# A change to a kernel

A Trainium2 kernel in raw Bass. Each change is traced through the code before it is run; then its result is given, and at the end why.

## The inputs

From the reference program:

~~~python
kernel_name = 'mk_flamingo_gated_d2_seqx_r8_1b9f37'
~~~

The reference program's inputs, by name, type and shape:

~~~text
x: float32 [16, 128, 256]
ctx_1024: float32 [16, 128, 128]
mask_BxS2_bf1: bool [16, 128]
g_xattn: float32 [2]
g_ffn: float32 [2]
L0_xattn_Wq: float32 [256, 2048]
L0_xattn_Wk: float32 [128, 2048]
L0_xattn_Wv: float32 [128, 2048]
L0_xattn_Wo: float32 [2048, 256]
L0_xattn_gq: float32 [128]
L0_xattn_gk: float32 [128]
L0_ffn_gate_W_packed: int32 [2048, 128]
L0_ffn_gate_scales: float32 [2048, 8]
L0_ffn_up_W_packed: int32 [2048, 128]
L0_ffn_up_scales: float32 [2048, 8]
L0_ffn_down_W_packed: int32 [256, 1024]
L0_ffn_down_scales: float32 [256, 64]
L1_xattn_Wq: float32 [256, 2048]
L1_xattn_Wk: float32 [128, 1024]
L1_xattn_Wv: float32 [128, 1024]
L1_xattn_Wo: float32 [2048, 256]
L1_ffn_W_router: float32 [8, 256]
L1_ffn_W_sgate: float32 [1, 256]
L1_ffn_Ws_gate_up: float32 [256, 1408]
L1_ffn_Ws_down: float32 [704, 256]
L1_ffn_We_gate_up: float32 [8, 256, 352]
L1_ffn_We_down: float32 [8, 176, 256]
~~~

## The kernel

This version passes the check below. Parts that the changes do not touch are left out, as marked.

~~~python
from contextlib import ExitStack
import concourse.bass as bass
from concourse import mybir
F32 = mybir.dt.float32
F32R = mybir.dt.float32r
I32 = mybir.dt.int32
U8 = mybir.dt.uint8
F8 = mybir.dt.float8e3
ALU = mybir.AluOpType
ACT = mybir.ActivationFunctionType
AX = mybir.AxisListType
P = 128
B = 16
D = 256
KD = D // P
H = 16
GB = 4
G = B // GB
N = GB * P
QH = 4
NQ = H // QH
EPS = 1e-5
MASKED = -float(2 ** 100)
SKV = 8
# ... lines 25 to 28 left out
def f32(ap):
    return ap.bitcast(F32)
class Core:
    def __init__(self, nc, ctx):
        self.nc, self.ctx = nc, ctx
        self.x = self.sb("x_sb", [P, B, D])
        self.ident = self.sb("ident", [P, P])
        self.gates = self.sb("gates", [P, 4])
        self.half = self.sb("half", [P, 16])
        self.bn, self.mv, self.rstd = self.sb("bn", [P, GB, 6]), self.sb("mv", [P, 7, GB]), self.sb("rstd", [P, GB])
        self.bank = [ctx.enter_context(nc.psum_tensor(f"bank{i}", [P, N], F32)) for i in range(8)]
        self.sems = []
        self.x_loaded = self.sem("x_loaded_first"), self.sem("x_loaded_rest")
    def sem(self, name):
        self.sems.append(self.nc.alloc_semaphore(name))
        return self.sems[-1]
# ... lines 45 to 48 left out
    def sb(self, name, shape, dt=F32):
        return self.ctx.enter_context(self.nc.sbuf_tensor(name, shape, dt))
# ... lines 51 to 58 left out
class TokenNorm:
    def __init__(self, nc, core, name, tiles=None):
        self.nc, self.core = nc, core
        self.bn, self.mv, self.rstd = tiles or (core.bn, core.mv, core.rstd)
        self.stats_ready, self.halves_ready, self.moments_ready, self.rstd_ready = self.sems = [
            core.sem(f"{n}_{name}") for n in ("stats_ready", "halves_ready", "moments_ready", "rstd_ready")]
    def statistics(self, dve, m):
        for b in range(GB):
            self.batch_statistics(m, b)
        self.moments(dve, m)
# ... lines 69 to 83 left out
    def root(self, pool, m):
        pool.wait_ge(self.moments_ready, m + 1)
        self.nc.gpsimd.tensor_tensor(self.rstd[:, :], self.mv[:, 1, :], self.core.half[:, 0:GB], ALU.pow).then_inc(self.rstd_ready, 1)
# ... lines 87 to 92 left out
        last = self.nc.vector.tensor_scalar(xn[:, b, :], flat(self.core.x[:, bass.ds(m * GB + b, 1), :]), self.mv[:, 0, b:b + 1],
                                            self.rstd[:, b:b + 1], ALU.subtract, ALU.mult)
# ... lines 95 to 98 left out
def flat(ap):
    return ap.rearrange("p a b -> p (a b)")
class EarlyWeights:
    def __init__(self, nc, core, offset, a):
        def at(name, shape, first):
            return nc.alloc_sbuf_tensor_at(name, shape, F32, offset=offset + 4 * first)
        self.v, self.k, self.o = at("v_early", [P, SKV * P], 0), at("k_early", [P, SKV * P], SKV * P), at("o_early", [P, H, D], 2 * SKV * P)
        self.ctx = at("ctx_early", [P, B, P], 2 * SKV * P + H * D)
        self.loaded = {n: core.sem(f"{n}_early_loaded") for n in "vkoc"}
        self.a = a
    def load(self, sp):
        a = self.a
        sp.dma_start(self.v[:, :], a["L1_xattn_Wv"]).then_inc(self.loaded["v"], 16)
# ... lines 112 to 222 stand in the diff
        Q0 C0 Rp1 T1 Q1 Kr2 S3 Qv0 Kr3 Sm2 Ch0 KN0 QT0 Cl0 Th1 Qv1 KH0 Qq0 W2 EX2 Sm3 QTc0 Tl1 Q2 R2 Qr0 EX3 C1
        Rp2 Qq1 QT1 Qv2 Q3 Ch1 R3 Qr1 T2 QTc1 Cl1 Qv3 Qq2 Qr2 KT0 Th2 KH1 Tl2 CT0 KTc0 W3 KH2 KT1 Rp3 QT2 C2 Qq3
        KH3 LNA0 KTc1 E0 QTc2 Ch2 E1 T3 KT2 Th3 KTc2 KT3 KTc3 Qp0 Qp1 Qp2 Cl2 QT3 Tl3 QTc3 LNB0 C3 Qr3 Ch3
        CT1 Cl3 Qp3 CN0 S4 Sm4"""
    only = {"LNA": 2, "LNB": 2, "X": 3, "CT": 2, "CN": NQ - 1, "E": NQ}
    order = []
    for word in text.split():
# ... lines 230 to 233 left out
def second_order():
    early = {(0, 0): "LA0", (0, 1): "LA1", (0, 2): "PL0", (0, 3): "E0 E1", (1, 0): "NA0", (1, 1): "NA1", (1, 2): "LB0", (1, 3): "LB1", (2, 0): "LB2",
# ... lines 236 to 240 left out
                 (1, 3): "NB2 NB3", (2, 0): "NX0 NX1", (2, 1): "RT0 RL0", (2, 2): "RS0", (2, 3): "RQ0"}
    final = """
        T0 Th0 Tl0 W0 EX1 S2 R1 Rp1 Sm2 C0 Ch0 Cl0 EA2 RQ1
# ... lines 244 to 249 stand in the diff
        if k + i // GB < G * NQ:
            order.extend((group, name, i % GB, j + 1) for name in names.split())
    def project(i, k):
        group, j = divmod(k - 1, NQ)
        if k < G * NQ:
            order.extend((group, name, i, j) for name in ("Q", "Qc"))
    def beside(words, g, routed):
        for word in words.split():
            name, i = word[:-1], int(word[-1])
            if name in ROUTE:
                if routed >= 0:
                    order.append((routed + 1, name, i, NQ - 1))
            elif name in NEXT:
                if g + 1 < G:
# ... lines 264 to 276 stand in the diff
    for k in range(G * NQ - 1):
        g, q = divmod(k, NQ)
        routed = g - 1 if q else g - 2
        for i in range(GB):
# ... lines 281 to 288 left out
            heads("Sm", i + 2, k)
            heads("C Ch Cl", i, k)
            beside(" ".join(w for w in behind.get((q, i), "").split() if w[:-1] != "SC"), g, routed)
# ... lines 292 to 297 stand in the diff
            order.append((G - 1, name, i, NQ - 1))
        elif name in ("SH", "XF", "WB", "E"):
            order.append((G - 1, name, i, NQ))
        else:
            heads(name, i, G * NQ - 1)
    return order
ROUTE = ("SR", "NA", "NM", "NB", "NX", "RT", "RL", "RS", "RQ", "RK", "PL", "SC")
# ... lines 305 to 310 stand in the diff
    def each(j, *names):
        return [(name, i, j) for i in range(4) for name in names]
    pre = NQ - 1
# ... lines 314 to 324 left out
    last = [s for j in range(1, NQ) for s in quad_order(j)
            if s[0] not in NEXT and not (j == NQ - 1 and s[0] in PROJ) and s[2] < NQ]
    last += [("LNF", 0, NQ)] + each(NQ, "W") + [("E", 0, NQ), ("E", 1, NQ)]
    return {"start": start, "first": first, "body": body, "last": last}
def with_weights(order, behind):
    out = []
    for name, i, j in order:
        out.append((name, i, j))
# ... lines 333 to 339 stand in the diff
        def sb(name, shape, dt=F32):
            return ctx.enter_context(nc.sbuf_tensor(f"{name}_a{L}", shape, dt))
        def pair(name, shape):
            return [sb(f"{name}_{p}", shape, F32R) for p in ("hi", "lo")]
        sems = {}
        def sem(name):
            if name not in sems:
                sems[name] = core.sem(f"{name}_a{L}")
            return sems[name]
# ... lines 349 to 354 left out
        ctx_raw = sb("ctx_raw", [P, GB, P])
# ... lines 356 to 360 left out
        if L == 0:
            q_tok = sb("q_tok", [P, 2, QH * P])
            q_sq = sb("q_sq", [P, 2, QH * P])
            k_raw = sb("k_raw", [P, GB, QH * P])
# ... lines 365 to 378 left out
        root = float(P) ** -0.5
        def out_of(b):
            return out_bank[b // 2][:, b % 2 * D:(b % 2 + 1) * D]
        def quads(g, j):
            return g * NQ + j
        def nth(per, m, i):
            return m * per + (i + 1)
        def round_of(name, g, j):
            if name in PROJ:
                return quads(g, j + 1)
            if name in NEXT:
                return g + 1
            if name in ROUTE:
# ... lines 392 to 398 stand in the diff
        filled = {n: sem(f"{n.lower()}_filled") for n in per if n not in ROUTE and n != "XF" and (L == 0 or n not in WEIGHTS)}
        released = {"X": sem("x_split"), "CT": sem("ct_split"), "K": sem("k_copied"), "KT": sem("kt_copied"),
                    "Q": sem("q_tok_copied" if L == 0 else "q_copied"), "QT": sem("q_copied")}
        if L == 0:
# ... lines 403 to 405 left out
            for part, order in orders.items():
                ring = [s for s in order if s[0] in RING]
                shift = len(ring) % 2 if part == "start" else 0
                rings[part] = ring, {s: (n + shift) % 2 for n, s in enumerate(ring)}
# ... lines 410 to 415 stand in the diff
        def walk(emit):
            if L == 0:
                for s in orders["start"]:
# ... lines 419 to 429 left out
        def bank_of(part, g, name, i, j):
# ... lines 431 to 433 left out
            return proj_bank[flat_ring.index((g, *fill)) % 2] if (g, *fill) in flat_ring else None
        @block.sync
        def _(sp):
# ... lines 437 to 442 stand in the diff
                    return slice(t * QH * P, (t + 1) * QH * P)
                def tokens(m):
                    own = slice(m * GB, (m + 1) * GB)
                    sp.dma_start(core.x[:, own, :], a["x"][own].rearrange("b s d -> s b d")).then_inc(core.x_loaded[m > 0], 16)
                def keys_of(t):
                    sp.dma_start(w["k_raw"][:, columns(t)], a["L0_xattn_Wk"][:, columns(t)]).then_inc(sem(f"wk_loaded{t}"), 16)
                def queries_of(t):
                    sp.dma_start(w["q_raw"][:, :, columns(t)], a["L0_xattn_Wq"].rearrange("(k p) n -> p k n", p=P)[:, :, columns(t)]).then_inc(sem(f"wq_loaded{t}"), 16)
# ... lines 451 to 457 left out
                sp.dma_start(w["v_raw"][:, :], a["L0_xattn_Wv"]).then_inc(sem("wv_loaded"), 16)
                sp.dma_start(w["o_raw"][:, :, :], a["L0_xattn_Wo"].rearrange("(h d) e -> d h e", d=P)).then_inc(sem("wo_loaded"), 16)
                for t in range(2, NQ):
                    keys_of(t)
                    queries_of(t)
                for m in range(1, G):
                    tokens(m)
# ... lines 465 to 470 stand in the diff
                sp.wait_ge(sem("cn_ready"), g)
                load(g)
            sp.wait_ge(filled["Q"], 4 * G * NQ)
# ... lines 474 to 478 left out
        def _(pe):
            def bank_free(part, g, step):
# ... lines 481 to 490 left out
                if at >= 2:
                    before, gb = ring, g
                elif part == "first":
                    before, gb = rings["start"][0], -1
                else:
                    before, gb = rings["body"][0], g - 1
# ... lines 497 to 499 left out
            def step(part, g, name, i, j):
# ... lines 501 to 503 left out
                if name in ROUTE:
                    router.tensor_step(pe, name, m, i, bank if name in RING else None)
                    return
# ... lines 507 to 512 stand in the diff
                    for b in range(GB):
                        last = nc.tensor.transpose(bank[:, b * P:(b + 1) * P], xn[:, b, i * P:(i + 1) * P], core.ident[:, :])
                elif name == "VT":
# ... lines 516 to 518 left out
                        last = nc.tensor.transpose(bank[:, a_ * P:(a_ + 1) * P], w["v_raw"][:, (4 * i + a_) * P:(4 * i + a_ + 1) * P], core.ident[:, :])
# ... lines 520 to 524 left out
                        last = nc.tensor.matmul(bank[:, h % 2 * D:(h % 2 + 1) * D], w["v_t"][:, h, :], w["o_raw"][:, h, :], start=True, stop=True)
# ... lines 526 to 532 left out
                elif name == "K":
                    if i % 2 == 0:
                        pe.wait_ge(sem("ct_split"), nth(2, g + (j + 1) // NQ, i // 2))
# ... lines 536 to 539 left out
                    last = three_pass(nc, bank[:, :], [c[:, i, :] for c in ct], [k[:, cols] for k in w["k"]], True, True)
                elif name == "Q":
                    if i == 0:
# ... lines 543 to 548 stand in the diff
                        last = three_pass(nc, bank[:, :], [a[:, k, i * P:(i + 1) * P] for a in xt], [a[:, k, cols] for a in w["q"]],
                                          k == 0, k == KD - 1)
                    for k in range(KD if L == 1 else 0):
# ... lines 552 to 557 left out
                elif name == "QT":
                    pe.wait_ge(sem("q_tok_copied"), nth(4, m, i))
                    for h in range(QH):
                        last = nc.tensor.transpose(bank[:, h * P:(h + 1) * P], q_tok[:, i % 2, h * P:(h + 1) * P], core.ident[:, :])
                elif name == "S":
                    if i == 0:
# ... lines 564 to 569 stand in the diff
                        keys = w["ctx_t"][:, bass.ds(batch * P, P)]
                    for h in range(QH):
                        last = nc.tensor.matmul(bank[:, h * P:(h + 1) * P], q[:, j % 2, h, i * P:(i + 1) * P],
# ... lines 573 to 611 left out
                last.then_inc(filled[name], 1)
# ... lines 613 to 615 left out
        def _(act):
            def step(part, g, name, i, j):
                m = round_of(name, g, j)
                fill = DRAINED.get(name, name)
# ... lines 620 to 625 stand in the diff
                    act.wait_ge(sem("s_filled"), 4 * G * NQ)
                    gate_up.weights_hi(act, i)
                if name in ("X", "CT", "KTc", "Qc", "QTc", "VTc", "VOc"):
                    act.wait_ge(filled[fill], nth(per[fill], m, i))
                if name == "X":
                    nc.scalar.activation(xt[0][:, i, :], bank[:, :], ACT.Copy).then_inc(sem("x_hi_ready"), 1)
                elif name == "CT":
                    nc.scalar.activation(flat(ct[0][:, 2 * i:2 * i + 2, :]), bank[:, 0:2 * P], ACT.Copy).then_inc(sem("ct_hi_ready"), 1)
                elif name == "WK":
                    act.wait_ge(sem(f"wk_loaded{i}"), 16)
                    cols = slice(i * QH * P, (i + 1) * QH * P)
                    nc.scalar.activation(w["k"][0][:, cols], w["k_raw"][:, cols], ACT.Copy).then_inc(sem("wk_hi"), 1)
                elif name == "WQ":
                    act.wait_ge(sem(f"wq_loaded{i}"), 16)
                    cols = slice(i * QH * P, (i + 1) * QH * P)
                    nc.scalar.activation(w["q"][0][:, :, cols], w["q_raw"][:, :, cols], ACT.Copy).then_inc(sem("wq_hi"), 1)
                elif name == "VTc":
                    nc.scalar.activation(flat(w["v_t"][:, 4 * i:4 * i + 4, :]), bank[:, :], ACT.Copy).then_inc(sem("vt_copied"), 1)
                elif name == "VOc":
                    nc.scalar.activation(flat(w["vo"][0][:, 2 * i:2 * i + 2, :]), bank[:, :], ACT.Copy).then_inc(sem("vo_hi"), 1)
# ... lines 646 to 664 left out
                elif name in ("EX", "EA"):
                    act.wait_ge(sem("bias_ready"), nth(4, m, i))
                    for h in range(QH) if L == 0 else range(1) if name == "EA" else range(1, QH):
                        scale = q_r[:, j % 2, i, h:h + 1] if L == 0 else root
                        last = nc.scalar.activation(probs[:, i % 2, h, :], s_bank[i % 2][:, h * P:(h + 1) * P] if L == 0 else scores[:, i % 2, h, :], ACT.Exp,
                                                    bias=nbias[:, i % 2, h:h + 1], scale=scale, accum_out=den[:, i % 2, h:h + 1])
                    if name == "EX":
                        last.then_inc(sem("exp_done"), 1)
                elif name == "Th":
                    act.wait_ge(sem("t_filled"), nth(4, m, i))
                    nc.scalar.activation(pt[0][:, :], t_bank[:, :], ACT.Copy).then_inc(sem("pt_hi_ready"), 1)
                elif name == "Ch":
                    act.wait_ge(sem("c_filled"), nth(4, m, i))
                    nc.scalar.activation(flat(pc[0][:, j % 2, i, :, :]), c_bank[:, :], ACT.Copy).then_inc(sem("pc_hi_ready"), 1)
                elif name == "CN":
# ... lines 680 to 685 left out
                    nc.scalar.activation(flat(cn[0][:, :, :]), flat(src[:, :, :]), ACT.Copy).then_inc(sem("cn_hi_ready"), 1)
# ... lines 687 to 689 left out
        def _(dve):
            def step(part, g, name, i, j):
                m = round_of(name, g, j)
                fill = DRAINED.get(name, name)
# ... lines 694 to 699 stand in the diff
                    gate_up.weights_lo(dve, i)
                elif name == "LNF":
                    norm_after.statistics(dve, 0)
                elif name == "LNA":
                    if L == 0:
                        dve.wait_ge(core.x_loaded[part != "start"], 16 if part == "start" else 16 * (G - 1))
                    norm.statistics(dve, m)
                elif name == "LNB":
                    norm.normalise(dve, m, xn, sem("xn_ready"))
# ... lines 709 to 712 left out
                elif name == "LB":
                    norm.normalise_batch(dve, m, i, xn, sem("xn_ready"))
                elif name == "X":
                    dve.wait_ge(sem("x_hi_ready"), nth(2, m, i))
                    nc.vector.tensor_tensor(xt[1][:, i, :], bank[:, :], f32(xt[0][:, i, :]), ALU.subtract).then_inc(sem("x_split"), 1)
                elif name == "CT":
                    dve.wait_ge(sem("ct_hi_ready"), nth(2, m, i))
                    hi, lo = (flat(c[:, 2 * i:2 * i + 2, :]) for c in ct)
# ... lines 721 to 729 left out
                elif name == "VOc":
                    dve.wait_ge(sem("vo_hi"), i + 1)
                    hi, lo = (flat(v[:, 2 * i:2 * i + 2, :]) for v in w["vo"])
# ... lines 733 to 768 left out
                            last = nc.vector.tensor_tensor_reduce(scores[:, i % 2, h, :], s_bank[i % 2][:, h * P:(h + 1) * P], w["bias"][:, batch * P:(batch + 1) * P],
                                                                  1.0, -3.0e38, ALU.add, ALU.max, nmax[:, i % 2, h:h + 1])
# ... lines 771 to 785 left out
                elif name == "Cl":
                    dve.wait_ge(sem("pc_hi_ready"), nth(4, m, i))
                    hi, lo = (flat(c[:, j % 2, i, :, :]) for c in pc)
                    nc.vector.tensor_tensor(lo, c_bank[:, :], f32(hi), ALU.subtract).then_inc(sem("pc_ready"), 1)
                elif name == "CM":
                    dve.wait_ge(sem("ctx_loaded"), m * 16 + 16)
                    mask = w["mask_col"][:, bass.ds(m * GB, GB)].unsqueeze(2).to_broadcast([P, GB, P])
                    nc.vector.tensor_tensor(cm[:, :, :], ctx_raw[:, :, :], mask, ALU.mult).then_inc(sem("ctx_masked"), 1)
                elif name == "CN":
                    dve.wait_ge(sem("cn_hi_ready"), m + 1)
                    src = ctx_raw if L == 0 else cm
                    nc.vector.tensor_tensor(flat(cn[1][:, :, :]), flat(src[:, :, :]), f32(flat(cn[0][:, :, :])),
                                            ALU.subtract).then_inc(sem("cn_ready"), 1)
                elif name == "E":
                    dve.wait_ge(sem("w_done"), g * H + (H if L == 0 or g < G - 1 else H - QH + 2 * i + 2))
# ... lines 801 to 803 left out
                    nc.vector.scalar_tensor_tensor(out=here, in0=out_bank[i][:, :], scalar=core.gates[:, L:L + 1], in1=here,
                                                   op0=ALU.mult, op1=ALU.add).then_inc(sem("out_read"), 1)
# ... lines 806 to 809 left out
        @block.gpsimd
        def _(pool):
# ... lines 812 to 817 stand in the diff
                elif name in ("LNA", "LM"):
                    norm.root(pool, m)
                elif name == "Rp":
                    pool.wait_ge(sem("rden_ready"), nth(4, m, i))
                    scale = rden[:, i % 2, :].unsqueeze(2).to_broadcast([P, QH, P])
                    nc.gpsimd.tensor_tensor(probs[:, i % 2, :, :], probs[:, i % 2, :, :], scale, ALU.mult).then_inc(sem("probs_scaled"), 1)
# ... lines 824 to 827 left out
                elif name == "KH":
# ... lines 829 to 831 left out
                    nc.gpsimd.tensor_tensor(keys, keys, scale, ALU.mult).then_inc(sem("kh_ready"), 1)
                elif name == "WK" and i >= 2:
                    pool.wait_ge(sem("wk_hi"), i + 1)
                    cols = slice(i * QH * P, (i + 1) * QH * P)
                    nc.gpsimd.tensor_tensor(w["k"][1][:, cols], w["k_raw"][:, cols], f32(w["k"][0][:, cols]), ALU.subtract).then_inc(sem("wk_split"), 1)
# ... lines 837 to 855 left out
def flamingo(nc, a, out):
    with ExitStack() as whole:
        core = Core(nc, whole)
        early, packed = None, None
        shared_space = (nc.sbuf_base + 31) // 32 * 32
        for layer in range(2):
            gate_up = None
            norm, router = TokenNorm(nc, core, f"a{layer}"), None
            if layer == 0:
                norm_ffn = TokenNorm(nc, core, "f0")
            else:
                whole.enter_context(nc.sbuf_tensor("router_space", [P, ROUTER_SPACE // 4], F32))
                router = Router(nc, core, a, shared_space)
            home = (nc.sbuf_base + 31) // 32 * 32
            with ExitStack() as ctx:
                def pair(name, shape):
                    return [ctx.enter_context(nc.sbuf_tensor(f"{name}_{p}{layer}", shape, F32R)) for p in ("hi", "lo")]
                def sb(name, shape, dt=F32):
                    return ctx.enter_context(nc.sbuf_tensor(f"{name}{layer}", shape, dt))
# ... lines 875 to 882 left out
                else:
                    w = {"vo": pair("wvo", [P, H, D])}
                    gate_up = SharedFront(nc, core, router)
                    w["q"], w["xt"] = pair("wq", [P, KD, H * P]), pair("xt_a", [P, KD, N])
                    w["ctx_t"] = sb("ctx_t", [P, B * P])
                    w["bias"] = sb("bias", [P, B * P])
# ... lines 889 to 902 stand in the diff
                early = EarlyWeights(nc, core, shared_space, a)
                feed_forward(nc, core, early, norm_ffn, packed)
                core.recycle_semaphores(list(early.loaded.values()))
class PackedWeights:
# ... lines 907 to 909 left out
    def __init__(self, nc, core, a, offset):
        self.nc, self.a = nc, a
        def at(name, shape, dt=F32):
            tile = nc.alloc_sbuf_tensor_at(f"{name}_dq", shape, dt, offset=self.end)
            self.end += 4 * int(shape[1] if len(shape) == 2 else shape[1] * shape[2] * shape[3])
            return tile
        self.end = offset
        self.words = at("words", [P, NF0 // P, 3, P], I32)
        self.scale_raw = at("scale_raw", [P, 3 * P])
        self.scale = at("scale", [P, NF0 // P, 3, 8])
        self.loaded = core.sem("packed_loaded")
    def load(self, sp):
        a = self.a
        def rows(v):
            return v.rearrange("(t p) c -> p t c", p=P)
        for m, name in enumerate(("gate", "up")):
            sp.dma_start(self.words[:, :, m, :], rows(a[f"L0_ffn_{name}_W_packed"])).then_inc(self.loaded, 16)
            sp.dma_start(self.scale_raw[:, m * P:(m + 1) * P].rearrange("p (t c) -> p t c", c=8), rows(a[f"L0_ffn_{name}_scales"])).then_inc(self.loaded, 16)
        for e in range(KD):
            sp.dma_start(self.words[:, :, 2, e * (P // 2):(e + 1) * (P // 2)],
                         a["L0_ffn_down_W_packed"][e * P:(e + 1) * P].rearrange("p (t c) -> p t c", c=P // 2)).then_inc(self.loaded, 16)
        sp.dma_start(self.scale_raw[:, 2 * P:3 * P].rearrange("p (e c) -> p e c", e=KD),
                     a["L0_ffn_down_scales"].rearrange("(e p) c -> p e c", p=P)).then_inc(self.loaded, 16)
    LOADS = 7
class SharedFront:
    def __init__(self, nc, core, router):
        self.nc, self.core, self.router = nc, core, router
        offset = (nc.sbuf_base + 31) // 32 * 32
        def at(name, shape, *kinds):
            tiles = [nc.alloc_sbuf_tensor_at(f"{name}_{view}", shape, dt, offset=self.end) for view, dt in kinds]
            self.end += 4 * shape[1] * shape[2]
            return tiles
        self.end = offset
        self.ws_raw, ws_lo = at("ws", [P, KD, 2 * I_SH], ("raw", F32), ("lo", F32R))
        self.we_raw, self.we_lo = at("we", [P, KD, 2 * E * I_MOE], ("raw", F32), ("lo", F32R))
        self.ws = at("ws", [P, KD, 2 * I_SH], ("hi", F32R)) + [ws_lo]
        self.xt_space = self.end
        self.xt = at("xt", [P, G, KD * N], ("hi", F32R)) + at("xt", [P, G, KD * N], ("lo", F32R))
        self.loaded, self.ws_hi, self.ws_split = core.sem("gate_up_loaded"), core.sem("ws_hi"), core.sem("ws_split")
        self.filled, self.x_hi_ready, self.released = core.sem("x_filled_f1"), core.sem("x_hi_ready_f1"), core.sem("x_released_f1")
    def load(self, dma, a):
        shared = a["L1_ffn_Ws_gate_up"].rearrange("(k c) n -> c k n", c=P)
        for half in range(2):
            dma.dma_start(self.ws_raw[:, :, half * FULL:(half + 1) * FULL], shared[:, :, half * I_SH:half * I_SH + FULL]).then_inc(self.loaded, 16)
            dma.dma_start(self.ws_raw[:, :, 2 * FULL + half * REST:2 * FULL + (half + 1) * REST],
                          shared[:, :, half * I_SH + FULL:(half + 1) * I_SH]).then_inc(self.loaded, 16)
        for k in range(KD):
            dma.dma_start(self.we_raw[:, k, :].rearrange("p (e n) -> p e n", e=E),
                          a["L1_ffn_We_gate_up"][:, k * P:(k + 1) * P, :].rearrange("e c n -> c e n")).then_inc(self.loaded, 16)
# ... lines 959 to 982 left out
def feed_forward(nc, core, early, norm, packed):
    NT = NF0 // P
    LAG = 2
    with ExitStack() as ctx:
        def sb(name, shape, dt=F32):
            return ctx.enter_context(nc.sbuf_tensor(f"{name}_f0", shape, dt))
        def pair(name, shape):
            return [sb(f"{name}_{p}", shape, F32R) for p in ("hi", "lo")]
        sems = {}
        def sem(name):
            if name not in sems:
                sems[name] = core.sem(f"{name}_f0")
            return sems[name]
# ... lines 996 to 1032 left out
        orders = {"start": start, "body": group_order(True, True), "last": group_order(True, False)}
        per = {"X": 2, "DG": NT, "DD": NT}
        filled = {n: sem(f"{n.lower()}_filled") for n in per}
        released = {n: sem(f"{n.lower()}_released") for n in filled}
        rings = {}
        for part, order in orders.items():
# ... lines 1039 to 1055 left out
        with nc.Block() as block:
            @block.sync
            def _(sp):
                sp.wait_ge(sem("value_ready"), 2 * NT)
                early.load(sp)
            @block.tensor
            def _(pe):
                def bank_free(part, g, step):
                    ring, slots = rings[part]
                    k = ring.index(step)
                    if k >= 2 or part != "start":
                        before, gb = (ring, g) if k >= 2 else (rings["body"][0], g - 1)
# ... lines 1068 to 1115 left out
            def _(act):
# ... lines 1117 to 1142 left out
            def _(dve):
# ... lines 1144 to 1147 left out
                def step(part, g, name, i, groups):
# ... lines 1149 to 1176 left out
                    elif name == "DG":
                        dve.wait_ge(sem("dg_hi_ready"), i + 1)
                        hi, lo = (v[:, :, :, i * P:(i + 1) * P] for v in gu)
# ... lines 1180 to 1223 left out
DUP = 64
# ... lines 1225 to 1231 left out
        self.nc, self.core, self.a, self.end = nc, core, a, offset
# ... lines 1233 to 1239 left out
        def sem(name):
            return core.sem(f"{name}_r")
        self.pay_space = offset
        self.pay = at("pay", [P, B, PAY])
        self.before, self.ones = at("before", [P, P], F32R), at("ones", [P, P], F32R)
# ... lines 1245 to 1257 left out
        self.norm = TokenNorm(nc, core, "f1", (at("bn", [P, GB, 6]), at("mv", [P, 7, GB]), at("rstd", [P, GB])))
# ... lines 1259 to 1263 left out
        self.loaded, self.normed = sem("loaded"), sem("normed")
        self.filled = {n: sem(f"{n.lower()}_filled") for n in ("SR", "NX", "RT", "RK")}
        self.released = {n: sem(f"{n.lower()}_released") for n in ("SR", "NX", "RT", "RK")}
# ... lines 1267 to 1271 left out
    def load(self, sp):
        sp.dma_start(self.raw[0:1, :], self.a["L1_ffn_W_sgate"]).then_inc(self.loaded, 16)
        sp.dma_start(self.raw[1:NF, :], self.a["L1_ffn_W_router"]).then_inc(self.loaded, 16)
# ... lines 1275 to 1311 left out
    def scalar_step(self, act, name, m, i, bank):
        nc = self.nc
        if name == "SR":
            act.wait_ge(self.filled["SR"], 1)
            nc.scalar.activation(flat(self.weights[:, :, :]), bank[:, 0:KD * NF], ACT.Copy).then_inc(self.released["SR"], 1)
        elif name == "NX":
            act.wait_ge(self.filled["NX"], 2 * m + i + 1)
            if m and i == 0:
                act.wait_ge(self.filled["RT"], m)
            nc.scalar.activation(self.tokens[:, i, :], bank[:, :], ACT.Copy).then_inc(self.released["NX"], 1)
        elif name == "RL":
            act.wait_ge(self.shifted_ready, m + 1)
            nc.scalar.activation(flat(self.expd[:, :, :]), flat(self.shifted[:, :, :]), ACT.Exp).then_inc(self.exp_ready, 1)
# ... lines 1325 to 1392 left out
        nc, before, tri, base = self.nc, self.before, self.tri, self.base
# ... lines 1394 to 1421 left out
    def sem(name):
        if name not in sems:
            sems[name] = core.sem(f"{name}_f1")
        return sems[name]
# ... lines 1426 to 1509 left out
    order = steps("NA 3 0", "NA 3 1", "NA 3 2", "NA 3 3", "NM 3")
# ... lines 1511 to 1523 left out
    filled = {"X": gate_up.filled, "XT": sem("xt_filled"), **router.filled}
# ... lines 1525 to 1872 left out
    def _(pool):
        for step in order:
            name, arg = step[0], step[1:]
            if name in ROUTE:
                router.gpsimd_step(pool, *routing(step))
            elif name == "DN":
                j, = arg
                pool.wait_ge(sem("dest_ready"), j + 1)
                pool.wait_ge(sem("y_ready"), j + 1)
                router.scatter(y_sb[:, j % 3, :], dest[:, j:j + 1], rows_out[:, :], sem(f"y_sent{j % 3}"))
# ... lines 1883 to 1903 left out
~~~

## The check

Each version is built for the chip and then run in the instruction-level simulator with its race detector on. The run must end, and the outputs must be finite and agree with the reference within bounds. A version can fail by a data race, a semaphore race, a deadlock, NaN or inf, wrong values, a read of memory that it has not written, or a refusal by the build. The simulator fills memory that was never written with NaN and refuses most reads of bytes that still belong to an earlier tile. The race detector takes semaphore waits and drains, with what follows from them, as order. Queue order serves between TensorE's matmuls and transposes, except in the row-tile case below; on another engine it does not order a compute instruction's write after an earlier compute instruction's read, whatever the distance. It also counts as data races, when nothing orders them, two engines on one PSUM bank and 32-partition quadrant, reads included; two matmuls from different row tiles of one tiling mode into one bank and quadrant; and two Pool instructions in which different Q7 cores both read or both write the same 16 partitions, the cores being counted from each operand's start partition. A wait on an engine's compute instruction covers its earlier compute instructions. Most reads of SBUF or PSUM bytes last written under another tensor's name are refused, padding included.

## Change 1, to the kernel above

~~~diff
--- before.py
+++ after.py
@@ -112,111 +112,102 @@
         sp.dma_start(self.k[:, :], a["L1_xattn_Wk"]).then_inc(self.loaded["k"], 16)
         sp.dma_start(self.ctx[:, :, :], a["ctx_1024"].rearrange("b s c -> s b c")).then_inc(self.loaded["c"], 16)
         sp.dma_start(self.o[:, :, :], a["L1_xattn_Wo"].rearrange("(h d) e -> d h e", d=P)).then_inc(self.loaded["o"], 16)
-def prepare_second(nc, core, Wq, w, a, early, norm):
-    kv, rep = SKV, H // SKV
-    nq_t, nk_t, nv_t = KD * H // 4, kv // 4, kv // 4
-    with ExitStack() as ctx:
+class SecondWeights:
+    PER = {"UV": SKV // 4, "UK": SKV // 4, "UC": G, "UQ": H // 2, "UO": H // 2, "UM": H // 2}
+    RELEASED = {"UO": "products_split", "UM": "products_split"}
+    def __init__(self, nc, core, a, w, early, ctx):
         def sb(name, shape, dt=F32):
             return ctx.enter_context(nc.sbuf_tensor(f"{name}_p1", shape, dt))
         def sem(name):
             return core.sem(f"{name}_p1")
-        q_raw = sb("q_raw", [P, KD, H * P])
-        k_raw, v_raw, o_raw, ctx_raw = early.k, early.v, early.o, early.ctx
-        v_t = sb("v_t", [P, kv, P])
-        loaded_q = [sem(f"loaded_q{k}") for k in range(KD)]
-        loaded_k, loaded_v, loaded_o = (early.loaded[n] for n in "kvo")
-        filled, hi_done, drained, split_done = (sem(n) for n in ("bank_filled", "hi_done", "transposes_drained", "split_done"))
-        q_t = sb("q_t", [P, H, KD, P])
-        k_t = sb("k_t", [P, kv, P])
-        maskrow, maskcol8 = sb("maskrow", [P, B * P], U8), sb("maskcol8", [P, B], U8)
-        loaded_c, loaded_m = early.loaded["c"], sem("loaded_m")
-        units = [("v_t", i) for i in range(nv_t)] + [("k_t", i) for i in range(nk_t)]
-        units += [("ctx", i) for i in range(G)] + [("vo", i) for i in range(H // 2)]
-        units += [("q_t", i) for i in range(nq_t)] + [("m", i) for i in range(KD * H // 4)]
-        def is_product(n):
-            return units[n][0] in ("vo", "m")
-        def before(n):
-            return sum(is_product(k) == is_product(n) for k in range(n))
-        with nc.Block() as block:
-            @block.sync
-            def _(sp):
-                for k in range(KD):
-                    sp.dma_start(q_raw[:, k, :], Wq[k * P:(k + 1) * P]).then_inc(loaded_q[k], 16)
-                sp.dma_start(maskrow[:, :], a["mask_BxS2_bf1"].rearrange("b s -> (b s)").partition_broadcast(P)).then_inc(loaded_m, 16)
-                with nc.allow_non_contiguous_dma("2 KB of mask, transposed"):
-                    sp.dma_start(maskcol8[:, :], a["mask_BxS2_bf1"].rearrange("b s -> s b")).then_inc(loaded_m, 16)
-            @block.gpsimd
-            def _(pool):
-                norm.root(pool, 0)
-            @block.tensor
-            def _(pe):
-                for n, (kind, i) in enumerate(units):
-                    out = core.bank[n % 8]
-                    if n >= 8:
-                        pe.wait_ge(split_done if is_product(n - 8) else drained, before(n - 8) + 1)
-                    if kind == "v_t":
-                        pe.wait_ge(loaded_v, 16)
-                        for a in range(4):
-                            last = nc.tensor.transpose(out[:, a * P:(a + 1) * P], v_raw[:, (4 * i + a) * P:(4 * i + a + 1) * P], core.ident[:, :])
-                    elif kind == "q_t":
-                        for s in loaded_q:
-                            pe.wait_ge(s, 16)
-                        for a in range(4):
-                            h, k = divmod(4 * i + a, KD)
-                            last = nc.tensor.transpose(out[:, a * P:(a + 1) * P], q_raw[:, k, h * P:(h + 1) * P], core.ident[:, :])
-                    elif kind == "k_t":
-                        pe.wait_ge(loaded_k, 16)
-                        for a in range(4):
-                            last = nc.tensor.transpose(out[:, a * P:(a + 1) * P], k_raw[:, (4 * i + a) * P:(4 * i + a + 1) * P], core.ident[:, :])
-                    elif kind == "ctx":
-                        pe.wait_ge(loaded_c, 16)
-                        for a in range(4):
-                            last = nc.tensor.transpose(out[:, a * P:(a + 1) * P], ctx_raw[:, 4 * i + a, :], core.ident[:, :])
-                    elif kind == "vo":
-                        if i == 0:
-                            pe.wait_ge(loaded_o, 16)
-                            pe.wait_ge(drained, nv_t)
-                        for a in range(2):
-                            h = 2 * i + a
-                            last = nc.tensor.matmul(out[:, a * D:(a + 1) * D], v_t[:, h // rep, :], o_raw[:, h, :], start=True, stop=True)
-                    else:
-                        pe.wait_ge(drained, nv_t + nk_t + G + i + 1)
-                        for a in range(4):
-                            h, k = divmod(4 * i + a, KD)
-                            last = nc.tensor.matmul(out[:, a * P:(a + 1) * P], q_t[:, h, k, :], k_t[:, h // rep, :], start=True, stop=True)
-                    last.then_inc(filled, 1)
-            def target(kind, i, part):
-                if kind == "vo":
-                    return flat(w["vo"][part][:, 2 * i:2 * i + 2, :])
-                return w["q"][part].rearrange("p k (h c) -> p h k c", c=P)[:, 2 * i:2 * i + 2, :, :]
-            def bank_view(n, kind):
-                return core.bank[n % 8][:, :].rearrange("p (h k c) -> p h k c", h=2, k=KD) if kind == "m" else core.bank[n % 8][:, :]
-            @block.scalar
-            def _(act):
-                for n, (kind, i) in enumerate(units):
-                    act.wait_ge(filled, n + 1)
-                    if kind == "v_t":
-                        nc.scalar.activation(flat(v_t[:, 4 * i:4 * i + 4, :]), core.bank[n % 8][:, :], ACT.Copy).then_inc(drained, 1)
-                    elif kind == "q_t":
-                        nc.scalar.activation(q_t[:, 2 * i:2 * i + 2, :, :].rearrange("p h k c -> p (h k c)"), core.bank[n % 8][:, :], ACT.Copy).then_inc(drained, 1)
-                    elif kind == "ctx":
-                        nc.scalar.activation(w["ctx_t"][:, i * N:(i + 1) * N], core.bank[n % 8][:, :], ACT.Copy).then_inc(drained, 1)
-                    elif kind == "k_t":
-                        nc.scalar.activation(flat(k_t[:, 4 * i:4 * i + 4, :]), core.bank[n % 8][:, :], ACT.Copy).then_inc(drained, 1)
-                    else:
-                        nc.scalar.activation(target(kind, i, 0), bank_view(n, kind), ACT.Copy).then_inc(hi_done, 1)
-            @block.vector
-            def _(dve):
-                norm.statistics(dve, 0)
-                dve.wait_ge(loaded_m, 32)
-                nc.vector.tensor_scalar(w["bias"][:, :], maskrow[:, :], 1.0, -MASKED, ALU.subtract, ALU.mult)
-                nc.vector.tensor_copy(w["mask_col"][:, :], maskcol8[:, :])
-                for n, (kind, i) in enumerate(units):
-                    if not is_product(n):
-                        continue
-                    dve.wait_ge(hi_done, before(n) + 1)
-                    nc.vector.tensor_tensor(target(kind, i, 1), bank_view(n, kind), f32(target(kind, i, 0)),
-                                            ALU.subtract).then_inc(split_done, 1)
+        self.nc, self.core, self.a, self.w, self.early = nc, core, a, w, early
+        self.q_raw = sb("q_raw", [P, KD, H * P])
+        self.v_t = sb("v_t", [P, SKV, P])
+        self.q_t = sb("q_t", [P, H, KD, P])
+        self.k_t = sb("k_t", [P, SKV, P])
+        self.maskrow, self.maskcol8 = sb("maskrow", [P, B * P], U8), sb("maskcol8", [P, B], U8)
+        self.loaded_q, self.loaded_m = sem("loaded_q"), sem("loaded_m")
+        self.filled, self.products_hi, self.products_split, self.copied = (sem(n) for n in ("unit_filled", "products_hi", "products_split", "transposes_copied"))
+    def place(self, order):
+        self.units = [(name, i) for _, name, i, _ in order if name in self.PER]
+        self.count = {}
+        for unit in self.units:
+            kind = unit[0] in self.RELEASED
+            self.count[unit] = 1 + sum((u[0] in self.RELEASED) == kind for u in self.count)
+        self.products = sum(u[0] in self.RELEASED for u in self.units)
+    def bank(self, name, i):
+        banks = self.core.bank[0:2] + self.core.bank[4:8]
+        return banks[self.units.index((name, i)) % len(banks)]
+    def load(self, sp):
+        nc, a = self.nc, self.a
+        sp.dma_start(self.q_raw[:, :, :], a["L1_xattn_Wq"].rearrange("(k p) n -> p k n", p=P)).then_inc(self.loaded_q, 16)
+        sp.dma_start(self.maskrow[:, :], a["mask_BxS2_bf1"].rearrange("b s -> (b s)").partition_broadcast(P)).then_inc(self.loaded_m, 16)
+        with nc.allow_non_contiguous_dma("2 KB of mask, transposed"):
+            sp.dma_start(self.maskcol8[:, :], a["mask_BxS2_bf1"].rearrange("b s -> s b")).then_inc(self.loaded_m, 16)
+    def made(self, engine, unit):
+        engine.wait_ge(self.products_split if unit[0] in self.RELEASED else self.copied, self.count[unit])
+    def tensor_step(self, pe, name, i):
+        nc, core, out = self.nc, self.core, self.bank(name, i)
+        n = self.units.index((name, i))
+        if n >= 6:
+            self.made(pe, self.units[n - 6])
+        if name == "UO":
+            if i == 0:
+                pe.wait_ge(self.early.loaded["o"], 16)
+            if i % 4 == 0:
+                self.made(pe, ("UV", i // 4))
+            for h in (2 * i, 2 * i + 1):
+                last = nc.tensor.matmul(out[:, h % 2 * D:(h % 2 + 1) * D], self.v_t[:, h * SKV // H, :], self.early.o[:, h, :], start=True, stop=True)
+        elif name == "UM":
+            if i % 4 == 0:
+                self.made(pe, ("UK", i // 4))
+            self.made(pe, ("UQ", i))
+            for a in range(4):
+                h, k = divmod(4 * i + a, KD)
+                last = nc.tensor.matmul(out[:, a * P:(a + 1) * P], self.q_t[:, h, k, :], self.k_t[:, h * SKV // H, :], start=True, stop=True)
+        else:
+            if i == 0:
+                pe.wait_ge(self.loaded_q if name == "UQ" else self.early.loaded[{"UV": "v", "UK": "k", "UC": "c"}[name]], 16)
+            for a in range(4):
+                n = 4 * i + a
+                if name == "UQ":
+                    source = self.q_raw[:, n % KD, n // KD * P:(n // KD + 1) * P]
+                elif name == "UC":
+                    source = self.early.ctx[:, n, :]
+                else:
+                    source = (self.early.v if name == "UV" else self.early.k)[:, n * P:(n + 1) * P]
+                last = nc.tensor.transpose(out[:, a * P:(a + 1) * P], source, core.ident[:, :])
+        last.then_inc(self.filled, 1)
+    def product(self, name, i, part, bank):
+        if name == "UO":
+            return flat(self.w["vo"][part][:, 2 * i:2 * i + 2, :]), bank[:, :]
+        return (self.w["q"][part].rearrange("p k (h c) -> p h k c", c=P)[:, 2 * i:2 * i + 2, :, :],
+                bank[:, :].rearrange("p (h k c) -> p h k c", h=2, k=KD))
+    def scalar_step(self, act, name, i):
+        nc, bank = self.nc, self.bank(name, i)
+        act.wait_ge(self.filled, self.units.index((name, i)) + 1)
+        if name in self.RELEASED:
+            target, source = self.product(name, i, 0, bank)
+            nc.scalar.activation(target, source, ACT.Copy).then_inc(self.products_hi, 1)
+            return
+        if name == "UQ":
+            target = self.q_t[:, 2 * i:2 * i + 2, :, :].rearrange("p h k c -> p (h k c)")
+        elif name == "UC":
+            target = self.w["ctx_t"][:, i * N:(i + 1) * N]
+        else:
+            target = flat((self.v_t if name == "UV" else self.k_t)[:, 4 * i:4 * i + 4, :])
+        nc.scalar.activation(target, bank[:, :], ACT.Copy).then_inc(self.copied, 1)
+    def vector_step(self, dve, name, i):
+        nc, w = self.nc, self.w
+        if name == "MB":
+            dve.wait_ge(self.loaded_m, 32)
+            nc.vector.tensor_scalar(w["bias"][:, :], self.maskrow[:, :], 1.0, -MASKED, ALU.subtract, ALU.mult)
+            nc.vector.tensor_copy(w["mask_col"][:, :], self.maskcol8[:, :])
+        elif name in self.RELEASED:
+            dve.wait_ge(self.products_hi, self.count[(name, i)])
+            bank = self.bank(name, i)
+            (hi, _), (lo, source) = (self.product(name, i, part, bank) for part in range(2))
+            nc.vector.tensor_tensor(lo, source, f32(hi), ALU.subtract).then_inc(self.products_split, 1)
 def quad_order(j):
     text = """
         K0 S1 Kc0 X0 EX0 Sm1 W0 R0 Kq0 K1 K2 W1 Rp0 K3 EX1 Kc1 Kq1 Kc2 Kr0 Kc3 X1 T0 R1 Th0 Kq2 S2 Kr1 Tl0 Kq3
@@ -244,6 +235,9 @@
         T1 Th1 Tl1 W1 EX2 S3 R2 Rp2 Sm3 SH0 C1 Ch1 Cl1 EA3 RK0
         T2 Th2 Tl2 PL0 W2 EX3 R3 Rp3 SH1 C2 Ch2 Cl2 SH2 XF0 WB0
         T3 Th3 Tl3 W3 SH3 WB1 C3 Ch3 Cl3 WB2 SH4 XF1 WB3 SH5 PL1 E0 E1"""
+    start = """
+        LNA0 UV0 UV1 UK0 UK1 UC0 UC1 LB0 LB1 LB2 LB3 UC2 X0 UC3 X1 UO0 UO1 UO2 UO3 UO4 UQ0 UO5 UQ1 UO6 UQ2 UO7 MB0 UQ3
+        UM0 UQ4 UM1 UQ5 UM2 UQ6 UM3 Q0 UQ7 UM4 UM5 Q1 UM6 Q2 UM7 Q3"""
     order = []
     def heads(names, i, k):
         group, j = divmod(k + i // GB - 1, NQ)
@@ -264,13 +258,16 @@
                     order.append((g, name, i, NQ - 1))
             elif g:
                 order.append((g - 1, name, i, NQ))
-    beside("LB0 LB1 LB2 LB3 X0 X1", -1, -1)
-    for i in range(GB):
-        project(i, 0)
+    for word in start.split():
+        if word[:-1] in PREPARE:
+            order.append((0, word[:-1], int(word[-1]), 0))
+        elif word[0] == "Q":
+            project(int(word[-1]), 0)
+        else:
+            beside(word, -1, -1)
     heads("S Sm EA EX", 0, 0)
     heads("S Sm EA", 1, 0)
     beside("CM0 CN0", -1, -1)
-    order.append((0, "SR", 0, NQ - 1))
     heads("R Rp", 0, 0)
     project(0, 1)
     project(1, 1)
@@ -292,6 +289,8 @@
             beside(" ".join(w for w in behind.get((q, i), "").split() if w[:-1] == "SC"), g, g - 2)
             heads("EA", i + 2, k)
             project(*((i + 2, k + 1) if i < 2 else (i - 2, k + 2)))
+            if (k, i) == (1, 0):
+                order.append((0, "SR", 0, NQ - 1))
     for word in final.split():
         name, i = word.rstrip("0123456789"), int(word[-1])
         if name in ROUTE:
@@ -305,6 +304,7 @@
 NEXT = ("LNA", "LNB", "LA", "LM", "LB", "X", "CT", "CM", "CN")
 PROJ = ("K", "Kc", "Kq", "Kr", "KN", "KH", "KT", "KTc", "Q", "Qc", "Qv", "Qq", "Qr", "Qp", "QT", "QTc")
 WEIGHTS = ("WK", "WQ", "VT", "VTc", "VO", "VOc")
+PREPARE = ("UV", "UK", "UC", "UO", "UQ", "UM", "MB")
 RING = ("X", "CT", "K", "Q", "KT", "QT", "SR", "NX", "RT", "RK", "XF", "VT", "VO")
 DRAINED = {"Kc": "K", "Qc": "Q", "Qv": "Q", "KTc": "KT", "QTc": "QT", "RL": "RT", "PL": "RK", "VTc": "VT", "VOc": "VO"}
 def orders_of():
@@ -333,7 +333,7 @@
         for word in behind.get(f"{name}{i}", "").split():
             out.append((word[:-1], int(word[-1]), 0))
     return out
-def attention(nc, core, block, layer, w, a, gate_up, norm, norm_after, packed, router):
+def attention(nc, core, block, layer, w, a, gate_up, norm, norm_after, packed, router, prep):
     L = layer
     ctx_dram = a["ctx_1024"]
     with ExitStack() as ctx:
@@ -392,7 +392,7 @@
                 return max(g - 1, 0)
             if name == "E":
                 return g
-            if name in WEIGHTS:
+            if name in WEIGHTS or name in PREPARE:
                 return 0
             return quads(g, j)
         per = {"X": 2, "CT": 2, "K": 4, "Q": 4, "KT": 4, "QT": 4, "NX": 2, "SR": 1, "RT": 1, "RK": 1, "XF": 2, "VT": 4, "VO": 8}
@@ -410,6 +410,7 @@
             assert all(len(rings[part][0]) % 2 == 0 and rings[part][0][-2:] == rings["body"][0][-2:] for part in ("first", "body"))
         else:
             flat_order = second_order()
+            prep.place(flat_order)
             flat_ring = [s for s in flat_order if s[1] in RING]
             released.update(router.released)
             released["XF"] = gate_up.released
@@ -437,6 +438,8 @@
             def load(g):
                 src = ctx_dram[bass.ds(g * GB, GB)].rearrange("b s c -> s b c")
                 sp.dma_start(ctx_raw[:, :, :], src).then_inc(sem("ctx_loaded"), 16)
+            if L == 1:
+                prep.load(sp)
             load(0)
             if L == 0:
                 def columns(t):
@@ -465,6 +468,7 @@
                 sp.dma_start(small[:, 0:2], a["g_xattn"].partition_broadcast(P)).then_inc(sem("small_loaded"), 16)
                 sp.dma_start(small[:, 2:4], a["g_ffn"].partition_broadcast(P)).then_inc(sem("small_loaded"), 16)
             if L == 1:
+                sp.wait_ge(prep.filled, len(prep.units))
                 router.load(sp)
                 router.blank_rows(sp)
             with sp.Fori(1, G) as g:
@@ -507,6 +511,10 @@
                 if name == "XF":
                     gate_up.transpose_tokens(0, i, bank)
                     return
+                if name in PREPARE:
+                    if name != "MB":
+                        prep.tensor_step(pe, name, i)
+                    return
                 if name == "X":
                     if i == 0:
                         pe.wait_ge(sem("xn_ready"), m + 1)
@@ -543,6 +551,8 @@
                         pe.wait_ge(sem("x_split"), nth(2, g + (j + 1) // NQ, 1))
                         if L == 0:
                             pe.wait_ge(sem("wq_split"), (j + 1) % NQ + 1)
+                    if L == 1 and m == 0 and i % 2 == 0:
+                        prep.made(pe, ("UM", i // 2))
                     h = (j + 1) % NQ * QH + i
                     cols = slice((j + 1) % NQ * QH * P, ((j + 1) % NQ + 1) * QH * P)
                     for k in range(KD if L == 0 else 0):
@@ -564,6 +574,8 @@
                         pe.wait_ge(sem("q_copied"), nth(4, quads(g, j), 3))
                         if L == 0:
                             pe.wait_ge(sem("kt_copied"), nth(4, quads(g, j), 3))
+                        elif quads(g, j) == 1:
+                            pe.wait_ge(prep.products_split, prep.products)
                     bank = s_bank[i % 2]
                     if L == 1:
                         batch = (g + j // NQ) * GB + i
@@ -620,6 +632,9 @@
                 bank = bank_of(part, g, name, i, j)
                 if name in ROUTE:
                     router.scalar_step(act, name, m, i, bank)
+                elif name in PREPARE:
+                    if name != "MB":
+                        prep.scalar_step(act, name, i)
                 elif name == "XF":
                     gate_up.tokens_hi(act, 0, i, bank)
                 elif name == "SH":
@@ -694,6 +709,8 @@
                 bank = bank_of(part, g, name, i, j)
                 if name in ROUTE:
                     router.vector_step(dve, name, m, i, bank)
+                elif name in PREPARE:
+                    prep.vector_step(dve, name, i)
                 elif name == "XF":
                     gate_up.tokens_lo(dve, 0, i, bank)
                 elif name == "SH":
@@ -812,6 +829,8 @@
             def step(part, g, name, i, j):
                 m = round_of(name, g, j)
                 if name in ROUTE:
+                    if name == "SR":
+                        pool.wait_ge(prep.filled, len(prep.units))
                     router.gpsimd_step(pool, name, m, i, None)
                 elif name == "LNF":
                     norm_after.root(pool, 0)
@@ -889,14 +908,14 @@
                     w["mask_col"] = sb("mask_col", [P, B])
                 if layer == 0:
                     packed = PackedWeights(nc, core, a, shared_space)
-                if layer == 1:
-                    prepare_second(nc, core, a["L1_xattn_Wq"], w, a, early, norm)
                 if layer == 0:
                     with nc.Block() as block:
-                        attention(nc, core, block, layer, w, a, gate_up, norm, norm_ffn, packed, router)
+                        attention(nc, core, block, layer, w, a, gate_up, norm, norm_ffn, packed, router, None)
                 else:
                     block = ctx.enter_context(nc.Block())
-                    attended = attention(nc, core, block, layer, w, a, gate_up, norm, norm_ffn, packed, router)
+                    with ExitStack() as dead:
+                        prep = SecondWeights(nc, core, a, w, early, dead)
+                    attended = attention(nc, core, block, layer, w, a, gate_up, norm, norm_ffn, packed, router, prep)
                     routed_feed_forward(nc, core, block, a, out, gate_up, router, home, attended)
             if layer == 0:
                 core.recycle_semaphores(norm_ffn.sems + [packed.loaded])
~~~

### Trace

1. Hunks in order.
 - `prepare_second` becomes `SecondWeights`: units UV, UK, UC, UO, UQ and UM, plus MB. Banks are `core.bank[0:2] + core.bank[4:8]`. Semaphores are `unit_filled`, `products_hi`, `products_split`, `transposes_copied`, `loaded_q` and `loaded_m`.
 - `second_order` gets a `start` text. SR moves to (k, i) == (1, 0).
 - `PREPARE` is added, `attention` takes `prep`, and `round_of` gives 0 for these names. `prep.place` runs on the order.
 - SP issues `prep.load(sp)` before `load(0)`, and waits `prep.filled` before `router.load`.
 - PE dispatches units. Q with m == 0 waits UM i//2. S at i == 0 and quad 1 waits all products.
 - ACT and DVE dispatch units. Pool waits `prep.filled` at SR.
 - `flamingo` builds `prep` inside `with ExitStack() as dead`, which closes before `attention`. The separate Block, with its barrier, is gone.

2. Unit list. 2 UV + 2 UK + 4 UC + 8 UO + 8 UQ + 8 UM = 32, with MB removed from `units`? `name in self.PER` excludes MB, so 32 stands. The tail is UQ3 21, UM0 20 or 22: the text has UO7, MB0, UQ3, UM0, UQ4, UM1, UQ5, UM2, UQ6, UM3, UQ7, UM4, UM5, UM6, UM7. Counting back from 31: UM7 31, UM6 30, UM5 29, UM4 28, UQ7 27, UM3 26, UQ6 25, UM2 24, UQ5 23, UM1 22, UQ4 21, UM0 20.

3. Do fill, hi and split counts agree? `self.count[unit]` is 1 plus the earlier units of the same kind. The last UM has count 16, matching `products` = 16. ACT waits `filled` at index + 1 in the same order that PE fills. DVE waits `products_hi` at its count. The counts match.

4. Is there a cycle? UO0 needs UV0, UM0 needs UK0 and UQ0, and all are earlier in the text. Q0 needs UM0 and Q2 needs UM1, both earlier too. UM7 (n = 31) waits unit 25. No backward dependency is printed.

5. Are statistics and root lost with the old block? `beside("LNA0", -1, -1)` appends (-1, "LNA", 0, 3), and `round_of` gives 0. DVE runs `norm.statistics(dve, 0)` and Pool runs `norm.root(pool, 0)` under `name in ("LNA", "LM")`. Both are replaced.

6. MB writes `bias` and `mask_col` with no increment. Sm and CM read them on DVE later, and the Trainium skill says DVE order alone does not make a same-engine read-after-write safe. The chain is: UM0 split comes after MB, PE's unit 26 (UM3) waits unit 20 (UM0) through `made`, ACT waits that fill, and DVE's UM3 waits `products_hi`. The wait covers MB before Sm, so this closes.

7. Does Q of quad 1 read `w["q"]` too early? Heads 4 and 5 come from UM2. PE's UM6 (n = 30) waited `products_split` for unit 24, which is UM2. Heads 6 and 7 come from UM3; Q2 of quad 1 is issued in the loop, and a T0 ahead of it would depend on DVE work after UM7. Part of that loop is left out, so only the UM2 half is settled.

8. PSUM handover. The last unit in each of the six banks is: 26 UM3 at 26 % 6 = 2, bank 4; 27 UQ7, bank 5; 28 UM4, bank 6; 29 UM5, bank 7; 30 UM6, bank 0; 31 UM7, bank 1. Each UM bank is read twice, by ACT for hi and by DVE in `nc.vector.tensor_tensor(lo, source, f32(hi), ALU.subtract)`. Which DVE reads has PE waited for when it leaves the units? Its highest product wait is unit 24, at UM6. Unit 25 is UQ6, a copy. UQ7 is waited through `self.made(pe, ("UQ", i))`. So the DVE reads of UM3 to UM7 are not covered by unit waits.

9. Next come Q3, then S0 and S1. `heads("S Sm EA EX", 0, 0)` gives group -1 and stored j 4, so quads = -4 + 4 = 0. S0 waits `q_copied` at nth(4, 0, 3) = 4. The new wait is `elif quads(g, j) == 1: pe.wait_ge(prep.products_split, prep.products)`, which does not fire at quad 0. S0 writes `s_bank[0]` and S1 writes `s_bank[1]`. The definition of `s_bank` is left out. If both lie among the six banks, at most one can be bank 5, so at least one was last read by a DVE split.

10. Does `q_copied` cover DVE? That needs Qc to be on DVE, or its engine to have waited for something that follows DVE's splits. ACT's list `if name in ("X", "CT", "KTc", "Qc", ...)` waits for the Q fill, which points to ACT as the copier; the L == 1 body is left out. With no printed wait ahead of it for DVE's UM7 split, an ACT completion covers ACT's hi reads and says nothing of that split. The Trainium skill's PSUM page asks for a semaphore guard by bank and quadrant between a TensorE write and a VectorE read. On the printed lines that guard arrives one quad late.

11. SBUF. `dead` closes before `attention` allocates, so its tensors start at the same base as `q_raw`. Sizes per partition: `q_raw` 2·16·128·4 = 16384, `v_t` 4096, `q_t` 16384, `k_t` 4096, `maskrow` 2048, `maskcol8` 16; 43024 in all. Previously a Block end separated these reads from every attention write.

12. Early attention writes include `load(0)`, a DMA into `ctx_raw`, and LB0 to LB3 into `xn`. SP issues the `q_raw` DMA and then the `ctx_raw` DMA with no wait. The Trainium skill's DMA page says that two DMAs through one queue are not ordered. LB0 to LB3 write `xn` ahead of UQ0 in the order, and no printed wait ties them to `unit_filled`. `ctx_raw` is allocated after six unseen lines. It escapes only if about 42 KiB precedes it, and `xn`, whose allocation is also unseen, has to escape too. Later, `q` is written at Qc0 while UM4 to UM6 still read `q_t` and `k_t`, so any overlap there is unordered as well.

13. The router space shares bytes with `early`. SP waits `prep.filled` at 32 before `router.load`, and Pool waits it at SR. PE's last read of `early` is UO7, which that count covers. This place closes.

14. Operand rules: `maskrow` U8 goes through `tensor_scalar` as in the old code. The UM `bank_view` expression is kept, and the F32R targets are unchanged. No new engine or memory pairing appears.

15. Weighing. The dead buffers may lie under attention tensors whose first writers carry no wait on the units. The first S of quad 0 also enters banks whose DVE reads PE has not waited for. Both would show as unordered accesses. The overlay comes first in time, as two SP DMAs at the block's start or as LB writes. It could also surface as a refused read of dead-buffer bytes owned by another name, but the unordered write stands before that read. The unseen allocation order and the unseen Qc body leave some room for a pass. A data race is forecast.

Verdict before the run: it fails with a data race (chance of passing: 22 in 100).

### Result

The version failed with a data race.

~~~text
PsumBankConflict: PSUM bank conflict (core 0): PE WRITE(bank4) and the earlier DVE READ(bank4) both use PSUM bank 4, partitions 0-31, and nothing orders them: the earlier instruction is DVE instruction #1092 and engine PE is only synchronized with DVE instructions through #1091.
Prior Instruction I-11732 : DVE TensorTensor wait:S[products_hi_p1]>=12 out=[dt.float32r@wq_lo1_set+768:[[4096, 128], [128, 2], [2048, 2], [1, 128]]] in=[dt.float32@bank4_set:[[512, 128], [1, 512]], dt.float32@wq_hi1_set+768:[[4096, 128], [128, 2], [2048, 2], [1, 128]]] op=AluOpType.subtract  update:S[products_split_p1]++1
Current Instruction I-8493 :  PE Matmult wait:S[q_copied_a1]>=4 out=[dt.float32@bank4_set:[[512, 128], [1, 128]]] in=[dt.float32@ctx_t1_set:[[2048, 128], [1, 128]], dt.float32@q_a1_set:[[4096, 128], [1, 128]]] start_tensor_calc=True stop_tensor_calc=True tile_size=(128, 128) tile_position=(0, 0) 
~~~

## Trying a fix

Steps 8 to 10 found this: PE's S0 of quad 0, holding only `q_copied_a1` >= 4, writes bank4 while the DVE split of UM3 (unit 26, `products_hi_p1` >= 12) reads it. The wait on `prep.products_split` must stand at quad 0, not quad 1.

~~~diff
--- before.py
+++ after.py
@@ -575,5 +575,5 @@
                         if L == 0:
                             pe.wait_ge(sem("kt_copied"), nth(4, quads(g, j), 3))
-                        elif quads(g, j) == 1:
+                        elif quads(g, j) == 0:
                             pe.wait_ge(prep.products_split, prep.products)
                     bank = s_bank[i % 2]
~~~

All 16 products precede S0 in the order, so waiting for 16 splits there adds no cycle. It covers UM3 to UM7 in all their banks, and every later PE step inherits it, including the quad 1 reads of `w["q"]`. The early writes over the dead buffers raised nothing before this message. Later writers in the left-out lines could still overlap them, but those behind an S fill are now ordered after the units. Chance of passing: 77 in 100.

The patched version passed the check.

The pass confirms that moving the wait to quad 0 closes the reported race and adds no cycle; the patched version was not run on a chip. It cures the fault and keeps the change. It gives up some overlap: no S may start until DVE has split all 16 products, UM7 included. That `xn` and `ctx_raw` lie over the dead buffers was a guess at left-out allocations.

## Why change 1 failed

The Trainium skill's PSUM page gives the rule: TensorE writing and VectorE reading one bank and quadrant at once is a collision, which the hardware does not arbitrate, so a semaphore has to guard the bank. Before the change, `prepare_second` had its own Block, which closed before attention began. If DVE lags, a chip is harmed by error 1004 or wrong data. An S write landing before the read would also spoil the low half of `w["q"]` (not run).

The trace in hindsight. The forecast was right. Steps 8 to 10 decided it.

Step 2 is false in "The tail is UQ3 21": UQ3 is unit 19. Its later indices hold.

Step 15 is false in "The overlay comes first in time" and, for the overlay, in "Both would show as unordered accesses": the reported conflict is in PSUM. The patched version keeps the `dead` stack and adds no wait before the early writes of steps 11 and 12, so they are not a fault under this check. What orders or separates those bytes is not printed.

Step 9 rested on the left-out `s_bank`, and step 10 on the left-out Qc body. The message confirms bank 4 for an S matmul and that `q_copied` does not cover the split.

To carry over. When a preparation phase loses its own Block and its PSUM banks pass to another user, list the last access to each bank by every other engine. Then check that the new user's first access to that bank, in its first round, is ordered after all of them, by its own wait or by one that its engine has already passed.
